# A change to a kernel

A Trainium2 kernel in raw Bass. Each change is traced through the code before it is run; then its result is given, and at the end why.

## The inputs

The reference program's inputs, by name, type and shape:

~~~text
x: float32 [16, 128, 256]
ctx_1024: float32 [16, 128, 256]
L0_attn_rkv_w: float32 [1536, 256]
L0_attn_out_w: float32 [256, 512]
L0_attn_time_decay: float32 [256]
L0_attn_time_first: float32 [256]
L0_attn_time_decay_rev: float32 [256]
L0_attn_time_first_rev: float32 [256]
L0_xattn_Wq: float32 [256, 256]
L0_xattn_bq: float32 [256]
L0_xattn_Wk: float32 [256, 256]
L0_xattn_bk: float32 [256]
L0_xattn_Wv: float32 [256, 256]
L0_xattn_bv: float32 [256]
L0_xattn_Wo: float32 [256, 256]
L0_xattn_bo: float32 [256]
L0_ffn_w_q: float32 [1024, 256]
L0_ffn_w_k: float32 [256, 256]
L0_ffn_w_v: float32 [256, 256]
L0_ffn_w_o: float32 [256, 1024]
L0_ffn_g1: float32 [256]
L0_ffn_g2: float32 [256]
L0_ffn_w_gate: float32 [8, 256]
L0_ffn_w1: float32 [8, 896, 256]
L0_ffn_w3: float32 [8, 896, 256]
L0_ffn_w2: float32 [8, 256, 896]
~~~

## The kernel

This version passes the check below. Parts that the changes do not touch are left out, as marked.

~~~python
from contextlib import ExitStack
import numpy as np
import concourse.bass as bass
from concourse import mybir
F32 = mybir.dt.float32
I32 = mybir.dt.int32
BF16 = mybir.dt.bfloat16
ALU = mybir.AluOpType
ACT = mybir.ActivationFunctionType
AX = mybir.AxisListType
P = 128
B, S, D = 16, 128, 256
TOK = B * S
DC = D // P
# ... lines 15 to 21 left out
E, FFN = 8, 896
# ... lines 23 to 29 stand in the diff
JOB = TILES * P
MAGIC = 12582912.0
# ... lines 32 to 37 left out
class Steps:
    def __init__(self, eng, sem):
        self.eng, self.sem, self.start, self.base, self.at = eng, sem, 0, 0, 0
    def did(self, ins):
        ins.then_inc(self.sem, 1)
        self.at += 1
    def wait(self):
        self.eng.wait_ge(self.sem, self.base + self.at)
    def turn(self, i, per):
        self.base, self.at = self.start + i * per, 0
    def done(self, turns, per):
        assert self.at == per, f"{self.at} steps a turn, not {per}"
        self.start += turns * per
        self.base, self.at = self.start, 0
# ... lines 52 to 57 left out
class Shared:
    def __init__(self, nc, t, out, top):
        self.nc, self.t, self.out, self.top = nc, t, out, top
# ... lines 61 to 70 stand in the diff
        self.normed_d = dram("normed_d", (TOK, D))
        self.expert_d = dram("expert_d", (SORTED, D))
        self.banks = top.enter_context(nc.psum_tensor("banks", [P, 8, 512], F32))
        self.consts = self.buffer(top, "consts", [C_END])
        self.ident = self.consts[:, C_ID:C_ID + P]
        self.magic = self.buffer(top, "magic", [1])
        self.minus_half = self.buffer(top, "minus_half", [4])
        self.logits = self.buffer(top, "logits", [B, E])
        self.ident16 = self.buffer(top, "ident16", [P], BF16)
# ... lines 80 to 86 left out
        self.attend_loads = self.semaphore("attend_loads")
        self.cross_inputs = ExitStack()
        self.cross_w = [self.buffer(self.cross_inputs, n, [DC, D]) for n in ("w_q", "w_k", "w_v", "w_o")]
        self.bqk = self.buffer(self.cross_inputs, "bqk", [2 * DC])
        self.bias_rows = self.buffer(self.cross_inputs, "bias_rows", [2, D])
# ... lines 92 to 97 stand in the diff
        self.x_turned = [self.buffer(self.mix_inputs, f"x_turned{d}", [DC, TOK]) for d in range(2)]
# ... lines 99 to 103 left out
        self.s_fill = self.semaphore("s_fill")
        self.s_held = self.semaphore("s_held")
    def semaphore(self, name):
        return self.top.enter_context(self.nc.semaphore(name))
    def buffer(self, stack, name, shape, dt=F32):
        return stack.enter_context(self.nc.sbuf_tensor(name, [P] + shape, dt))
    def begin(self, sp, stage):
        sp.sem_inc(self.begins[stage], 1)
    def load_mix_inputs(self, sp):
        t = self.t
        for src, dst in ((t["rkv_t"], self.w_rkv), (t["x_fwd_t"], self.x_turned[0]), (t["x_bwd_t"], self.x_turned[1]),
                         (t["out_t"], self.w_out)):
            sp.dma_start(dst[:, :, :], src.rearrange("(c p) n -> p c n", p=P)).then_inc(self.mix_loads, 16)
    def load_cross_weights(self, sp):
        t = self.t
        for n, dst in zip(("wq", "wk", "wv", "wo"), self.cross_w):
            sp.dma_start(dst[:, :, :], t[n].rearrange("(c p) n -> p c n", p=P)).then_inc(self.cross_loads, 16)
# ... lines 121 to 123 left out
    def load_cross_rows(self, sp, j, n):
# ... lines 125 to 150 stand in the diff
    pool_clipped = k.semaphore("pool_clipped")
# ... lines 152 to 246 stand in the diff
            for a in range(DVE_TILES):
                last = dve.tensor_scalar(level[j][:, a, :], level[j][:, a, :], stat[j][:, LOW, a:a + 1],
                                         stat[j][:, HIGH, a:a + 1], ALU.max, ALU.min)
            last.then_inc(clipped, 1)
        dve.tensor_copy(k.ident16[:, :], k.ident).then_inc(k.s_fill, 1)
# ... lines 252 to 258 stand in the diff
            for a in range(TILES):
# ... lines 260 to 282 stand in the diff
                last = pool.tensor_scalar(level[j][:, a, :], level[j][:, a, :], stat[j][:, LOW, a:a + 1],
                                          stat[j][:, HIGH, a:a + 1], ALU.max, ALU.min)
            last.then_inc(pool_clipped, 1)
# ... lines 286 to 302 stand in the diff
                    pe.wait_ge(bank_read, n * BANKS_JOB + b + 1)
# ... lines 304 to 316 stand in the diff
def mix_stage(k):
    nc, t, banks = k.nc, k.t, k.banks
# ... lines 319 to 357 left out
    def in_groups(emit, eng, st=None, per=None):
# ... lines 359 to 371 left out
    def sync(sp):
# ... lines 373 to 375 left out
        def element(g, more):
            if more:
                sp.wait_ge(mix_var, g + 2)
                load_group(g + 1)
            sp.wait_ge(mix_normed, g + 1)
            sp.dma_start(k.mixed_d[bass.ds(g * GT, GT), :].rearrange("(b p) n -> p b n", p=P),
                         k.mixed[:, :, :]).then_inc(mix_stored, 16)
        sp.sem_inc(mix_stored, 16)
# ... lines 384 to 387 left out
        with sp.Fori(0, GROUPS - 1) as g:
            element(g, True)
# ... lines 390 to 395 stand in the diff
    def tensor(pe):
        pe.wait_ge(small_loads, 32)
        pe.wait_ge(k.mix_loads, 16 * 4)
        def project(g, u, n, wait=True):
# ... lines 400 to 417 left out
        def step(u, n, g, is_first, is_last):
            if u < 2 or not is_last:
                project(g + (u + 2) // UNITS, (u + 2) % UNITS, n + 2)
            if u == 1 and not is_first:
                project_out(g - 1)
# ... lines 423 to 426 left out
    def scalar(act):
        st = k.steps["act"]
        def begin(u, n):
# ... lines 430 to 442 left out
        def step(u, n, g, is_first, is_last):
            if u < 2 or not is_last:
                begin((u + 2) % UNITS, n + 2)
# ... lines 446 to 452 left out
    def gpsimd(pool):
        st = k.steps["pool"]
# ... lines 455 to 473 left out
        def scale(g):
            pool.wait_ge(mix_var, g + 2)
            pool.tensor_tensor(ln_scale[:, :], ln_eps[:, :], k.minus_half[:, 0:GB], ALU.pow).then_inc(mix_scale, 1)
        def step(u, n, g, is_first, is_last):
            if u < 3 or not is_last:
                new_parts((u + 1) % UNITS, n + 1)
            add_old(u, n)
            if u == 2 and not is_first:
                scale(g - 1)
# ... lines 483 to 489 left out
    def vector(dve):
        st = k.steps["dve"]
# ... lines 492 to 516 left out
        def finish(u, n):
# ... lines 518 to 525 left out
            to = y[:, u, :, :] if u < DC else y[:, u, :, ::-1]
# ... lines 527 to 550 left out
        def step(u, n, g, is_first, is_last):
            scans(u, n)
            if u < 2 or not is_last:
                gaps((u + 2) % UNITS, n + 2)
            if u == 3 and not is_first:
                norm_rows(g - 1)
            if u == 1 and not is_first:
                dve.wait_ge(mix_out, g)
            if u or not is_first:
                finish((u - 1) % UNITS, n - 1)
            if u == 2 and not is_first:
                norm(g - 1)
# ... lines 563 to 580 left out
def norm_stats(k, dve, st, stats, mean, eps, rows):
    st.did(dve.bn_stats(stats, rows))
    st.wait()
    dve.sem_inc(k.s_held, 1)
# ... lines 585 to 587 left out
def cross_stage(k):
    nc, t, banks = k.nc, k.t, k.banks
# ... lines 590 to 595 stand in the diff
        spread = [k.buffer(own, f"spread{h}", [HALF, S]) for h in range(2)]
# ... lines 597 to 604 left out
        joined = [k.buffer(own, f"joined{j}", [D]) for j in range(2)]
# ... lines 606 to 611 stand in the diff
    qk_read = k.semaphore("qk_read")
# ... lines 613 to 623 left out
    heads_turned = k.semaphore("heads_turned")
    heads_t_ready = k.semaphore("heads_t_ready")
# ... lines 626 to 629 left out
    k.cross_stored = [k.semaphore(f"cross_stored{j}") for j in range(2)]
    LOADS = 7
    TURNS = B // 2
# ... lines 633 to 665 stand in the diff
        pe.sem_inc(scores_ready, 2)
        pe.sem_inc(probs_turned, 4)
        def front(j, n, i, begin=False):
            pe.wait_ge(rows_in[j], 32 * i + 32)
            if not begin:
                pe.wait_ge(heads_t_ready, n)
# ... lines 672 to 692 left out
        def scores(j, h, n, begin=False):
# ... lines 694 to 718 left out
                last.then_inc(heads_summed, 1)
        def turn_heads(j, n, more):
            pe.wait_ge(heads_ready, n + 2)
            pe.wait_ge(x_t_ready, n + 1 + more)
            for c in range(DC):
                last = pe.transpose(banks[:, TURN, c * P:(c + 1) * P],
                                    heads[j][:, HALF * c:HALF * (c + 1), :].rearrange("p h d -> p (h d)"), k.ident)
            last.then_inc(heads_turned, 1)
        def join(j, n, more):
            pe.wait_ge(heads_t_ready, n + 2)
            pe.wait_ge(v_read, n + 1 + more)
# ... lines 730 to 762 stand in the diff
                               bias=bqk[:, DC + c:DC + c + 1])
            for c in range(DC):
                last = act.activation(q_t[j][:, c, :], banks[:, QK, c * P:(c + 1) * P], ACT.Identity,
                                      bias=bqk[:, c:c + 1])
            last.then_inc(qk_read, 1)
        def soften(h, n):
            act.wait_ge(scores_read, 2 * n + h + 1)
            act.activation(probs[h][:, :, :], probs[h][:, :, :], ACT.Exp, scale=float(XK) ** -0.5).then_inc(exp_ready, 1)
        def collect(h, n):
            for m in range(2):
                act.wait_ge(probs_turned, 4 * n + 2 * h + m + 5)
                act.copy(probs_t[h][:, 4 * m:4 * m + 4, :], banks[:, PROBS_T + m, :].rearrange(
                    "p (a s) -> p a s", a=4)).then_inc(probs_t_ready, 1)
        def back(j, n):
# ... lines 777 to 796 stand in the diff
        head_mask = k.consts[:, C_HEAD:C_HEAD + HALF]
# ... lines 798 to 802 left out
        def add_bias(j, n, i, begin=False):
            pool.wait_ge(rows_in[j], 32 * i + 32)
            if not begin:
                pool.wait_ge(joined_read, n)
            pool.tensor_tensor(x_bias[j][:, :], x_in[j][:, :], bias_rows[:, 1, :], ALU.add).then_inc(bias_added, 1)
# ... lines 808 to 820 stand in the diff
        in_steps(step, pool)
        scale(1, B - 1)
    def vector(dve):
        st = k.steps["dve"]
        def take_values(j, n):
            dve.wait_ge(v_ready, n + 1)
            dve.tensor_tensor(v_ones[j][:, :, 0:XK], banks[:, V, 0:D].rearrange("p (h d) -> p h d", h=XH),
                              bias_rows[:, 0, :].rearrange("p (h d) -> p h d", h=XH), ALU.add).then_inc(v_read, 1)
        def peaks(h, n):
# ... lines 830 to 834 left out
            dve.tensor_tensor(probs[h][:, :, :], chunk, wide(peak[h][:, :], S), ALU.subtract).then_inc(scores_read, 1)
# ... lines 836 to 842 left out
        def join(j, n, i):
# ... lines 844 to 848 left out
            dve.wait_ge(cross_scale, n + 1)
# ... lines 850 to 861 stand in the diff
        dve.wait_ge(k.cross_loads, 16 * LOADS)
        dve.sem_inc(joined_read, 1)
# ... lines 864 to 873 stand in the diff
def attend_stage(k):
    nc, t, banks = k.nc, k.t, k.banks
# ... lines 876 to 880 left out
    k.expert_loads = k.semaphore("expert_loads")
# ... lines 882 to 913 left out
    LOADS, TURNS = 6, B // 2
    TURN, Q, KV, PROBS_T, Q_T = 0, 1, 3, 4, 6
    MAX, MIN, SCALE, INV, BASE, LOW, HIGH, TMP = range(8)
    HALF_HD = HD // 2
    def in_steps(emit, eng, st=None, per=None):
        emit(0, 0, -1, False, 2)
        if st:
            st.done(1, st.at)
        with eng.Fori(0, TURNS - 2) as i:
            if st:
                st.turn(i, per)
            for j in (1, 0):
                emit(j, 2 * i + 2 - j, i, True, 2)
        if st:
            st.done(TURNS - 2, per)
        for j, n, more in ((1, B - 3, 2), (0, B - 2, 1), (1, B - 1, 0)):
            emit(j, n, (n - 1) // 2, True, more)
    def sync(sp):
        k.begin(sp, "attend")
        def load(dst, sem, n):
            sp.dma_start(dst[:, :], k.crossed_d[bass.ds(n * S, S), :]).then_inc(sem, 16)
        def load_row(j, n, begin=False):
# ... lines 936 to 938 left out
        def load_expert(j, n, i):
# ... lines 940 to 946 stand in the diff
            for src, dst in ((hidden, k.hidden_d), (normed, k.normed_d)):
                sp.dma_start(dst[bass.ds(n * S, S), :], src[j][:, :]).then_inc(attend_stored[j], 16)
            if res:
                load(row_res[j], res_loaded[j], n + 2)
            if rows:
                load_row(1 - j, n + 5)
        sp.dma_start(k.level_steps[:, :, :], k.steps_d.rearrange("m p a -> p m a")).then_inc(k.expert_loads, 16)
        for j in range(2):
            sp.sem_inc(attend_stored[j], 32)
# ... lines 956 to 976 left out
        def project(n, begin=False):
# ... lines 978 to 1062 left out
    def scalar(act):
        act.wait_ge(k.begins["attend"], 1)
        act.wait_ge(k.attend_loads, 16 * LOADS)
        def take_x(n):
            act.wait_ge(s["xn_turned"], n + 1)
            act.copy(xn_t[:, :, :], banks[:, TURN, 0:D].rearrange("p (c s) -> p c s", c=DC)).then_inc(s["xn_t_ready"], 1)
        def round_kv(j, n):
            act.wait_ge(s["kv_scaled"], n + 1)
            for a in range(2 * KVH):
                last = act.activation(kvq[j][:, a, :], banks[:, KV, a * HD:(a + 1) * HD], ACT.Identity,
                                      bias=k.magic[:, :], scale=kv_stat[:, INV, a:a + 1])
# ... lines 1074 to 1105 left out
        def step(j, n, i, prev, more):
            if more:
                take_x(n + 1)
            soften(n)
            if more:
                round_kv(1 - j, n + 1)
            take_probs(n)
            if more:
                take_q(n + 1)
            take_outputs(n)
            if prev:
                take_hn(n - 1)
            if more:
                take_k(n + 1)
            if prev:
                take_logits(n - 1)
# ... lines 1122 to 1128 left out
    def gpsimd(pool):
# ... lines 1130 to 1134 left out
        def scale(a, name, n):
            pool.wait_ge(s[name + "_var"], n + 1)
            pool.tensor_tensor(rms[a][:, 2:3], rms[a][:, 1:2], k.minus_half[:, 0:1], ALU.pow).then_inc(s[name + "_scale"], 1)
        def step(j, n, i, prev, more):
            pool.wait_ge(s["share_ready"], n + 1)
            pool.tensor_tensor(probs[:, :, :], probs[:, :, :], wide(share[:, :], S), ALU.mult).then_inc(s["probs_ready"], 1)
            if more:
                rotate(n + 1)
            if prev:
                scale(1, "hn", n - 1)
            if more == 2:
                scale(0, "xn", n + 2)
# ... lines 1147 to 1152 left out
        st = k.steps["dve"]
# ... lines 1154 to 1247 left out
        def step(j, n, i, prev, more):
            mask_scores(n)
            if more:
                kv_stats(n + 1)
            shares(n)
            if more:
                rotate_q(n + 1)
                kv_finish(1 - j, n + 1)
            if prev:
                h_stats(1 - j, n - 1, i)
            if more == 2:
                x_stats(j, n + 2, i + 2 - j)
            if prev:
                h_norm(1 - j, n - 1)
            if more == 2:
                x_norm(j, n + 2)
# ... lines 1264 to 1277 left out
    nc, t, banks = k.nc, k.t, k.banks
# ... lines 1279 to 1283 left out
        both = k.buffer(own, "both", [B, E])
# ... lines 1285 to 1290 left out
        before = k.buffer(own, "before", [E, B])
# ... lines 1292 to 1331 left out
        st = k.steps["dve"]
        iota = each(k.consts[:, C_IOTA:C_IOTA + E], B)
        def step(ins):
            st.did(ins)
            st.wait()
# ... lines 1337 to 1348 left out
        step(dve.scalar_tensor_tensor(out=other[:, :, :], in0=chosen[0][:, :, :], scalar=LOWEST, in1=less[:, :, :],
                                      op0=ALU.mult, op1=ALU.add))
# ... lines 1351 to 1369 left out
        step(dve.scalar_tensor_tensor(out=a[:, SHIFT, :], in0=a[:, BEGIN, :], scalar=float(ROWS), in1=before[:, :, 0],
                                      op0=ALU.mult, op1=ALU.subtract))
# ... lines 1372 to 1379 left out
        step(dve.scalar_tensor_tensor(out=lane[:, :, :], in0=block_of[:, :, :], scalar=-float(ROWS), in1=sums[:, :, :],
                                      op0=ALU.mult, op1=ALU.add))
# ... lines 1382 to 1395 left out
def experts_stage(k):
    nc, t, banks = k.nc, k.t, k.banks
# ... lines 1398 to 1424 left out
    UP, TURN, Y = 0, 4, 6
    TURNS = BLOCKS // 2
    assert BLOCKS % 2
    AHEAD = 4
    def in_steps(emit, eng):
        emit(0, 0, 0, False, 2)
        with eng.Fori(0, TURNS - 1) as i:
            for j in (1, 0):
                emit(j, 2 * i + 2 - j, i, True, 2)
        emit(1, BLOCKS - 2, TURNS - 1, True, 1)
        emit(0, BLOCKS - 1, TURNS - 1, True, 0)
# ... lines 1436 to 1441 left out
        def store(j, n):
            sp.wait_ge(y_ready, n + 3)
            sp.dma_start(k.expert_d[bass.ds(n * ROWS, ROWS), :], y[j][:, :]).then_inc(expert_stored[j], 16)
# ... lines 1445 to 1479 left out
        def step(j, n, i, prev, more):
            expert = expert_of(n)
            last_expert = expert_of(n - 1) if prev else None
            pe.wait_ge(parts_ready, n + 1)
            for f in range(FC):
                up_product(j, n, f, expert)
                if prev:
                    down_product(1 - j, n - 1, f, last_expert)
                if more and f == 1:
                    turn(1 - j, n + 1, i + 1 if prev else 0)
# ... lines 1490 to 1498 left out
    def scalar(act):
# ... lines 1500 to 1506 left out
        def first_chunk(j, n, f):
            act.wait_ge(up_summed, FC * n + f + 1)
            at, _ = bank(j, f)
            for m in range(2):
                last = act.activation(chunk[slot(j, f)][:, m, :], banks[:, at, m * D:m * D + ROWS], ACT.Copy,
                                      scale=steps[j][:, m, f * DC:f * DC + 1])
# ... lines 1513 to 1520 left out
        def step(j, n, i, prev, more):
            for f in range(FC):
                first_chunk(j, n, f)
                if f:
                    soften(j, n, f - 1)
                if more and f == 2:
                    take_rows(1 - j, n + 1)
            soften(j, n, FC - 1)
            if prev:
                take_y(1 - j, n - 1, i)
# ... lines 1531 to 1536 left out
    def vector(dve):
        def second_chunk(j, n, f):
# ... lines 1539 to 1541 left out
            at, _ = bank(j, f)
# ... lines 1543 to 1550 left out
        def step(j, n, i, prev, more):
            for f in range(FC):
                second_chunk(j, n, f)
                if f:
                    multiply(j, n, f - 1)
            multiply(j, n, FC - 1)
# ... lines 1557 to 1559 left out
        def gather(j, n, begin=False):
# ... lines 1561 to 1567 left out
        def split(j, n, begin=False):
# ... lines 1569 to 1578 left out
        def step(j, n, i, prev, more):
            if more == 2:
                gather(j, n + 2)
            if more:
                split(1 - j, n + 1, not prev)
# ... lines 1584 to 1590 left out
def finish_stage(k):
    nc, t = k.nc, k.t
    GROUP = 4
    N_GROUPS = B // GROUP
    with ExitStack() as own:
# ... lines 1596 to 1601 left out
        scale = k.buffer(own, "finish_scale", [GROUP])
# ... lines 1603 to 1606 left out
    finish_scale = k.semaphore("finish_scale")
# ... lines 1608 to 1634 left out
    def vector(dve):
        st = k.steps["dve"]
# ... lines 1637 to 1641 left out
        for g in range(N_GROUPS):
            tiles = range(GROUP * g, GROUP * (g + 1))
# ... lines 1644 to 1671 left out
def decoder_layer(nc, t, out):
    with ExitStack() as top:
        k = Shared(nc, t, out, top)
        stages = [stage(k) for stage in STAGES]
        steps = {eng: k.semaphore(f"{eng}_steps") for eng in ("dve", "act", "pool")}
# ... lines 1677 to 1726 left out
def laid_out(x, ctx_1024, L0_attn_rkv_w, L0_attn_out_w, L0_attn_time_decay, L0_attn_time_first,
# ... lines 1728 to 1730 left out
    def columns(*vectors):
        return np.concatenate([v.reshape(-1, P) for v in vectors]).T
    qkv = np.concatenate([L0_ffn_w_q, L0_ffn_w_k, L0_ffn_w_v])
    tiles = [qkv.reshape(-1, P, DC, P).transpose(1, 2, 0, 3).reshape(P, -1, P),
# ... lines 1735 to 1744 stand in the diff
        "x_fwd_t": x.reshape(TOK, D).T,
        "x_bwd_t": x[:, ::-1].reshape(TOK, D).T,
        "ctx_t": ctx_1024.reshape(TOK, D).T,
# ... lines 1748 to 1770 left out
~~~

## The check

Each version is built for the chip and then run in the instruction-level simulator with its race detector on. The run must end, and the outputs must be finite and agree with the reference within bounds. A version can fail by a data race, a semaphore race, a deadlock, NaN or inf, wrong values, a read of memory that it has not written, or a refusal by the build. The simulator fills memory that was never written with NaN and refuses most reads of bytes that still belong to an earlier tile.

## Change 1, to the kernel above

~~~diff
--- before.py
+++ after.py
@@ -23,7 +23,8 @@
 FC = FFN // P
 LEVELS = 15.0
 TILES = 14
-JOBS = 27
+NUMBERS = 3 + E
+WHOLES = 2 * E
 ROWS = P
 BLOCKS = (2 * TOK + E * (ROWS - 1)) // ROWS
 SORTED = BLOCKS * ROWS
@@ -61,10 +62,9 @@
         self.steps = {}
         def dram(name, shape, dt=F32):
             return nc.dram_tensor(name, shape, dt, kind="Internal").ap()
-        self.attend_w_d = dram("attend_w_d", (3, P, JOB))
-        self.levels_d = dram("levels_d", (2 * E, P, JOB), BF16)
-        self.steps_d = dram("steps_d", (2 * E, P, TILES))
-        self.down_d = dram("down_d", (E, P, JOB))
+        self.numbers_d = dram("numbers_d", (NUMBERS, P, JOB))
+        self.levels_d = dram("levels_d", (WHOLES, P, JOB), BF16)
+        self.steps_d = dram("steps_d", (WHOLES, P, TILES))
         self.mixed_d = dram("mixed_d", (TOK, D))
         self.crossed_d = dram("crossed_d", (TOK, D))
         self.hidden_d = dram("hidden_d", (TOK, D))
@@ -92,6 +92,8 @@
         self.x_in = [self.buffer(self.cross_inputs, f"x_in{j}", [D]) for j in range(2)]
         self.ctx_t = [self.buffer(self.cross_inputs, f"ctx_t{j}", [DC, S]) for j in range(2)]
         self.mixed = self.buffer(self.cross_inputs, "mixed", [GB, D])
+        self.whole_raw = [self.buffer(self.cross_inputs, f"whole_raw{j}", [TILES, P]) for j in range(2)]
+        self.whole_in = [self.semaphore(f"whole_in{j}") for j in range(2)]
         self.cross_loads = self.semaphore("cross_loads")
         self.rows_in = [self.semaphore(f"rows_in{j}") for j in range(2)]
         self.mix_inputs = ExitStack()
@@ -125,26 +127,42 @@
         sp.dma_start(self.x_in[j][:, :], self.mixed_d[bass.ds(n * S, S), :]).then_inc(self.rows_in[j], 16)
         sp.dma_start(self.ctx_t[j][:, :, :], self.t["ctx_t"].rearrange("(c p) n -> p c n", p=P)[
             :, :, bass.ds(n * S, S)]).then_inc(self.rows_in[j], 16)
+    def load_whole(self, sp, j, n):
+        sp.dma_start(self.whole_raw[j][:, :, :], self.t["weight_jobs"][bass.ds(NUMBERS + n, 1)].rearrange(
+            "o p (a b) -> (o p) a b", a=TILES)).then_inc(self.whole_in[j], 16)
     def load_attend_weights(self, sp):
         t = self.t
         for m in range(3):
             sp.dma_start(self.attend_w[:, TILES * m:TILES * (m + 1), :],
-                         self.attend_w_d[m].rearrange("p (a b) -> p a b", a=TILES)).then_inc(self.attend_loads, 16)
+                         self.numbers_d[m].rearrange("p (a b) -> p a b", a=TILES)).then_inc(self.attend_loads, 16)
         sp.dma_start(self.gate_w[:, :, :], t["gate_t"].rearrange("(c p) e -> p c e", p=P)).then_inc(self.attend_loads, 16)
         for m in range(2):
             sp.dma_start(self.gains[:, m, :], t["rows"][2 + m:3 + m, :].to_broadcast([P, D])).then_inc(self.attend_loads, 16)
+MAX, MIN, SCALE, INV, BASE, LOW, HIGH, TMP = range(8)
+def group_steps(dve, st, a, groups):
+    def step(ins):
+        st.did(ins)
+        st.wait()
+    dve.tensor_reduce(a[:, MAX, :], groups, AX.X, ALU.max)
+    step(dve.tensor_reduce(a[:, MIN, :], groups, AX.X, ALU.min))
+    step(dve.tensor_tensor(a[:, TMP, :], a[:, MAX, :], a[:, MIN, :], ALU.subtract))
+    step(dve.tensor_scalar(a[:, SCALE, :], a[:, TMP, :], 1e-5, 1.0 / LEVELS, ALU.max, ALU.mult))
+    step(dve.reciprocal(a[:, INV, :], a[:, SCALE, :]))
+    step(dve.scalar_tensor_tensor(out=a[:, TMP, :], in0=a[:, MIN, :], scalar=-1.0, in1=a[:, INV, :],
+                                  op0=ALU.mult, op1=ALU.mult))
+    step(dve.tensor_scalar(a[:, BASE, :], a[:, TMP, :], MAGIC, MAGIC, ALU.add, ALU.subtract))
+    step(dve.tensor_scalar(a[:, TMP, :], a[:, BASE, :], 0.0, LEVELS, ALU.max, ALU.min))
+    step(dve.tensor_scalar(a[:, LOW, :], a[:, TMP, :], -1.0, MAGIC, ALU.mult, ALU.add))
+    return dve.tensor_scalar(a[:, HIGH, :], a[:, LOW, :], LEVELS, None, ALU.add)
 def prep_stage(k):
     nc, t, banks = k.nc, k.t, k.banks
     with ExitStack() as own:
         raw = [k.buffer(own, f"raw{j}", [TILES, P]) for j in range(3)]
         level = [k.buffer(own, f"level{j}", [TILES, P]) for j in range(3)]
         turned = [k.buffer(own, f"turned{j}", [TILES, P]) for j in range(3)]
-        level16 = [k.buffer(own, f"level16_{j}", [TILES, P], BF16) for j in range(2)]
-        turned16 = [k.buffer(own, f"turned16_{j}", [TILES, P], BF16) for j in range(2)]
         stat = [k.buffer(own, f"stat{j}", [8, TILES]) for j in range(3)]
     raw_in = [k.semaphore(f"raw_in{j}") for j in range(3)]
     stored = [k.semaphore(f"stored{j}") for j in range(3)]
-    step_stored = [k.semaphore(f"step_stored{j}") for j in range(2)]
     scale_ready = k.semaphore("scale_ready")
     rounded = k.semaphore("rounded")
     clipped = k.semaphore("clipped")
@@ -152,95 +170,55 @@
     tiles_turned = k.semaphore("tiles_turned")
     bank_read = k.semaphore("bank_read")
     dequantised = k.semaphore("dequantised")
-    TURNS, BANKS_JOB = JOBS // 3, 4
+    TURNS, BANKS_JOB = NUMBERS // 3 - 1, 4
     DVE_TILES = 12
-    MAX, MIN, SCALE, INV, BASE, LOW, HIGH, TMP = range(8)
     def in_pipeline(emit, eng, st=None, per=None):
-        for j in range(3):
-            emit(j, j, 0, 3, False)
-        if st:
-            st.done(1, per)
-        with eng.Fori(0, TURNS - 2) as i:
+        with eng.Fori(0, TURNS) as i:
             if st:
                 st.turn(i, per)
             for j in range(3):
-                emit(j, 3 * i + 3 + j, i + 1, 3, j < 2)
+                emit(j, 3 * i + j, i, 3)
         if st:
-            st.done(TURNS - 2, per)
-        for j in range(3):
-            emit(j, JOBS - 3 + j, TURNS - 1, 2 - j, j < 2)
+            st.done(TURNS, per)
+        for n in range(3 * TURNS, NUMBERS):
+            emit(n % 3, n, n // 3, NUMBERS - 1 - n)
     def sync(sp):
         def load(j, n):
             sp.dma_start(raw[j][:, :, :], t["weight_jobs"][bass.ds(n, 1)].rearrange(
                 "o p (a b) -> (o p) a b", a=TILES)).then_inc(raw_in[j], 16)
-        def store(j, n, i):
+        def store(j, n):
             sp.wait_ge(bank_read, (n + 2) * BANKS_JOB)
-            if isinstance(i, int) and i == 0:
-                src, dst = turned[j], k.attend_w_d[j:j + 1]
-            elif j < 2:
-                src, dst = turned16[j], k.levels_d[bass.ds(2 * i - 2 + j, 1)]
-            else:
-                src, dst = turned[j], k.down_d[bass.ds(i - 1, 1)]
-            sp.dma_start(dst.rearrange("o p (a b) -> (o p) a b", a=TILES), src[:, :, :]).then_inc(stored[j], 16)
-        def element(j, n, i, more=True, begin=False):
-            sp.wait_ge(rounded, n + 1)
-            if more:
+            sp.dma_start(k.numbers_d[bass.ds(n, 1)].rearrange("o p (a b) -> (o p) a b", a=TILES),
+                         turned[j][:, :, :]).then_inc(stored[j], 16)
+        def element(j, n, more=True, begin=False):
+            if more:
+                sp.wait_ge(rounded, n + 1)
                 load(j, n + 3)
-            if j < 2 and not (isinstance(i, int) and i == 0):
-                sp.dma_start(k.steps_d[bass.ds(2 * i - 2 + j, 1)].rearrange("o p a -> (o p) a"),
-                             stat[j][:, SCALE, :]).then_inc(step_stored[j], 16)
             if not begin:
-                store((j + 1) % 3, n - 2, i if j == 2 else i - 1)
+                store((j + 1) % 3, n - 2)
         for j in range(3):
             load(j, j)
             sp.sem_inc(stored[j], 16)
-            if j < 2:
-                sp.sem_inc(step_stored[j], 32)
-        for j in range(3):
-            element(j, j, 0, begin=(j < 2))
-        for j in range(3):
-            element(j, 3 + j, 1)
+        for n in range(2):
+            element(n, n, begin=True)
         k.load_mix_inputs(sp)
         k.load_cross_weights(sp)
-        with sp.Fori(2, TURNS - 1) as i:
-            for j in range(3):
-                element(j, 3 * i + j, i)
+        with sp.Fori(0, TURNS) as i:
+            for d in range(3):
+                element((2 + d) % 3, 3 * i + 2 + d)
+        for n in range(3 * TURNS + 2, NUMBERS):
+            element(n % 3, n, more=False)
+        for n in range(NUMBERS - 2, NUMBERS):
+            store(n % 3, n)
         for j in range(3):
-            element(j, JOBS - 3 + j, TURNS - 1, more=False)
-        for j in (1, 2):
-            store(j, JOBS - 3 + j, TURNS - 1)
-        for j in range(3):
-            sp.wait_ge(stored[j], 16 * (TURNS + 1))
-        for j in range(2):
-            sp.wait_ge(step_stored[j], 16 * (TURNS + 1))
+            sp.wait_ge(stored[j], 16 * (1 + len(range(j, NUMBERS, 3))))
     def vector(dve):
         st = k.steps["dve"]
         def steps_of(j, n, i):
-            a = stat[j]
             dve.wait_ge(raw_in[j], 16 * i + 16)
             dve.wait_ge(dequantised, n + 1)
-            if j < 2:
-                dve.wait_ge(step_stored[j], 16 * i + 16)
-            dve.tensor_reduce(a[:, MAX, :], raw[j][:, :, :], AX.X, ALU.max)
-            st.did(dve.tensor_reduce(a[:, MIN, :], raw[j][:, :, :], AX.X, ALU.min))
-            st.wait()
-            st.did(dve.tensor_tensor(a[:, TMP, :], a[:, MAX, :], a[:, MIN, :], ALU.subtract))
-            st.wait()
-            st.did(dve.tensor_scalar(a[:, SCALE, :], a[:, TMP, :], 1e-5, 1.0 / LEVELS, ALU.max, ALU.mult))
-            st.wait()
-            st.did(dve.reciprocal(a[:, INV, :], a[:, SCALE, :]))
-            st.wait()
-            st.did(dve.scalar_tensor_tensor(out=a[:, TMP, :], in0=a[:, MIN, :], scalar=-1.0,
-                                            in1=a[:, INV, :], op0=ALU.mult, op1=ALU.mult))
-            st.wait()
-            st.did(dve.tensor_scalar(a[:, BASE, :], a[:, TMP, :], MAGIC, MAGIC, ALU.add, ALU.subtract))
-            st.wait()
-            st.did(dve.tensor_scalar(a[:, TMP, :], a[:, BASE, :], 0.0, LEVELS, ALU.max, ALU.min))
-            st.wait()
-            st.did(dve.tensor_scalar(a[:, LOW, :], a[:, TMP, :], -1.0, MAGIC, ALU.mult, ALU.add))
-            st.wait()
-            dve.tensor_scalar(a[:, HIGH, :], a[:, LOW, :], LEVELS, None, ALU.add).then_inc(scale_ready, 1)
-        def element(j, n, i, more, whole):
+            group_steps(dve, st, stat[j], raw[j][:, :, :]).then_inc(scale_ready, 1)
+        def element(j, n, i, more):
             if more:
                 steps_of((j + 1) % 3, n + 1, i + (j + 1) // 3)
             dve.wait_ge(rounded, n + 1)
@@ -252,7 +230,7 @@
         steps_of(0, 0, 0)
         st.done(1, 8)
         in_pipeline(element, dve, st, 24)
-        st.done(1, 16)
+        st.done(1, st.at)
     def scalar(act):
         def round_levels(j, n):
             act.wait_ge(scale_ready, n + 1)
@@ -260,23 +238,22 @@
                 last = act.activation(level[j][:, a, :], raw[j][:, a, :], ACT.Identity, bias=k.magic[:, :],
                                       scale=stat[j][:, INV, a:a + 1])
             last.then_inc(rounded, 1)
-        def take_tiles(j, n, i, whole):
+        def take_tiles(j, n, i):
             act.wait_ge(stored[j], 16 * i + 16)
-            to = turned16[j] if whole else turned[j]
             for b in range(BANKS_JOB):
                 tiles = min(4, TILES - 4 * b)
                 act.wait_ge(tiles_turned, n * BANKS_JOB + b + 1)
-                act.copy(to[:, 4 * b:4 * b + tiles, :],
+                act.copy(turned[j][:, 4 * b:4 * b + tiles, :],
                          banks[:, 4 * (j % 2) + b, 0:tiles * P].rearrange("p (a b) -> p a b", a=tiles)).then_inc(bank_read, 1)
-        def element(j, n, i, more, whole):
+        def element(j, n, i, more):
             if more > 1:
                 round_levels((j + 2) % 3, n + 2)
-            take_tiles(j, n, i, whole)
+            take_tiles(j, n, i)
         round_levels(0, 0)
         round_levels(1, 1)
         in_pipeline(element, act)
     def gpsimd(pool):
-        def element(j, n, i, more, whole):
+        def element(j, n, i, more):
             pool.wait_ge(rounded, n + 1)
             pool.sem_inc(k.s_held, 1)
             for a in range(DVE_TILES, TILES):
@@ -286,17 +263,14 @@
             pool.wait_ge(clipped, n + 1)
             pool.wait_ge(pool_clipped, n + 1)
             pool.sem_inc(k.s_held, 1)
-            if whole:
-                last = pool.tensor_scalar(level16[j][:, :, :], level[j][:, :, :], -MAGIC, None, ALU.add)
-            else:
-                for a in range(TILES):
-                    last = pool.tensor_scalar(level[j][:, a, :], level[j][:, a, :], -MAGIC,
-                                              stat[j][:, SCALE, a:a + 1], ALU.add, ALU.mult)
+            for a in range(TILES):
+                last = pool.tensor_scalar(level[j][:, a, :], level[j][:, a, :], -MAGIC,
+                                          stat[j][:, SCALE, a:a + 1], ALU.add, ALU.mult)
             last.then_inc(dequantised, 1)
         pool.sem_inc(dequantised, 3)
         in_pipeline(element, pool)
     def tensor(pe):
-        def element(j, n, i, more, whole):
+        def element(j, n, i, more):
             pe.wait_ge(dequantised, n + 4)
             for b in range(BANKS_JOB):
                 if j == 0:
@@ -304,13 +278,8 @@
                 if j == 2:
                     pe.wait_ge(bank_read, (n - 1) * BANKS_JOB + b + 1)
                 for a in range(min(4, TILES - 4 * b)):
-                    to = banks[:, 4 * (j % 2) + b, a * P:(a + 1) * P]
-                    if whole:
-                        last = pe.matmul(to, level16[j][:, 4 * b + a, :], k.ident16[:, :], start=True, stop=True)
-                    else:
-                        last = pe.transpose(to, level[j][:, 4 * b + a, :], k.ident)
+                    last = pe.transpose(banks[:, 4 * (j % 2) + b, a * P:(a + 1) * P], level[j][:, 4 * b + a, :], k.ident)
                 last.then_inc(tiles_turned, 1)
-        pe.wait_ge(k.s_fill, 3)
         pe.sem_inc(bank_read, BANKS_JOB)
         in_pipeline(element, pe)
     return sync, tensor, vector, scalar, gpsimd
@@ -390,6 +359,7 @@
         sp.wait_ge(mix_stored, 32)
         for j in range(2):
             k.load_cross_rows(sp, j, j)
+            k.load_whole(sp, j, j)
         element(GROUPS - 1, False)
         k.begin(sp, "cross")
         sp.wait_ge(mix_stored, 16 * GROUPS + 16)
@@ -590,6 +560,10 @@
     (wq, wk, wv, wo), bqk, bias_rows, x_in, ctx_t = k.cross_w, k.bqk, k.bias_rows, k.x_in, k.ctx_t
     rows_in = k.rows_in
     with ExitStack() as own:
+        level = [k.buffer(own, f"whole_level{j}", [TILES, P]) for j in range(2)]
+        whole = [k.buffer(own, f"whole{j}", [TILES, P], BF16) for j in range(2)]
+        whole_t = [k.buffer(own, f"whole_t{j}", [TILES, P], BF16) for j in range(2)]
+        stat = [k.buffer(own, f"whole_stat{j}", [8, TILES]) for j in range(2)]
         x_t = [k.buffer(own, f"x_t{j}", [DC, S]) for j in range(2)]
         q_t = [k.buffer(own, f"q_t{j}", [DC, S]) for j in range(2)]
         k_t = [k.buffer(own, f"k_t{j}", [DC, S]) for j in range(2)]
@@ -606,6 +580,20 @@
         ln = [k.buffer(own, f"cross_ln{j}", [12]) for j in range(2)]
         crossed = [k.buffer(own, f"crossed{j}", [D]) for j in range(2)]
     k.cross_inputs.close()
+    raw, raw_in = k.whole_raw, k.whole_in
+    scale_ready = k.semaphore("whole_scale_ready")
+    rounded = k.semaphore("whole_rounded")
+    clipped = k.semaphore("whole_clipped")
+    pool_clipped = k.semaphore("whole_pool_clipped")
+    whole_ready = k.semaphore("whole_ready")
+    whole_turned = k.semaphore("whole_turned")
+    whole_read = k.semaphore("whole_read")
+    whole_stored = [k.semaphore(f"whole_stored{j}") for j in range(2)]
+    steps_stored = [k.semaphore(f"whole_steps_stored{j}") for j in range(2)]
+    assert WHOLES == B
+    DVE_TILES = 12
+    ROUNDS = TILES // 2
+    ROUND_PARTS = (range(0, 6), range(6, 11), range(11, TILES))
     x_turned = k.semaphore("cross_x_turned")
     x_t_ready = k.semaphore("x_t_ready")
     qk_ready = k.semaphore("qk_ready")
@@ -633,33 +621,54 @@
     TURN, QK, V, SCORES, PROBS_T, HEADS = 0, 1, 2, 3, 5, 7
     joined_read = k.semaphore("joined_read")
     def in_steps(emit, eng, st=None, per=None):
-        emit(0, 0, -1, False, True)
+        emit(0, 0, -1, False, 2)
         if st:
             st.done(1, st.at)
-        with eng.Fori(0, TURNS - 1) as i:
+        with eng.Fori(0, TURNS - 2) as i:
             if st:
                 st.turn(i, per)
             for j in (1, 0):
-                emit(j, 2 * i + 2 - j, i, True, True)
+                emit(j, 2 * i + 2 - j, i, True, 2)
         if st:
-            st.done(TURNS - 1, per)
-        emit(1, B - 1, TURNS - 1, True, False)
+            st.done(TURNS - 2, per)
+        for j, n, more in ((1, B - 3, 2), (0, B - 2, 1), (1, B - 1, 0)):
+            emit(j, n, (n - 1) // 2, True, more)
     def sync(sp):
-        for j in range(2):
-            sp.sem_inc(k.cross_stored[j], 16)
         def store(j, n):
             sp.wait_ge(cross_normed, n + 1)
             sp.dma_start(k.crossed_d[bass.ds(n * S, S), :], crossed[j][:, :]).then_inc(k.cross_stored[j], 16)
-        with sp.Fori(0, TURNS - 1) as i:
-            for j in range(2):
-                n = 2 * i + j
+        def store_steps(j, n):
+            sp.wait_ge(scale_ready, n + 1)
+            sp.dma_start(k.steps_d[bass.ds(n, 1)].rearrange("o p a -> (o p) a"), stat[j][:, SCALE, :]).then_inc(
+                steps_stored[j], 16)
+        def store_whole(j, n):
+            sp.wait_ge(whole_read, ROUNDS * n + ROUNDS + 1)
+            sp.dma_start(k.levels_d[bass.ds(n, 1)].rearrange("o p (a b) -> (o p) a b", a=TILES),
+                         whole_t[j][:, :, :]).then_inc(whole_stored[j], 16)
+        def step(j, n, i, prev, more):
+            if more == 2:
+                sp.wait_ge(rounded, n + 1)
+                k.load_whole(sp, j, n + 2)
                 sp.wait_ge(v_ready, n + 1)
                 sp.wait_ge(bias_added, n + 1)
                 k.load_cross_rows(sp, j, n + 2)
-                store(j, n)
+            if more:
+                store_steps(1 - j, n + 1)
+            if prev:
+                store(1 - j, n - 1)
+                store_whole(1 - j, n - 1)
         for j in range(2):
-            store(j, B - 2 + j)
+            sp.sem_inc(k.cross_stored[j], 16)
+            sp.sem_inc(whole_stored[j], 16)
+            sp.sem_inc(steps_stored[j], 16)
+        store_steps(0, 0)
+        in_steps(step, sp)
+        store(1, B - 1)
+        store_whole(1, B - 1)
+        for j in range(2):
             sp.wait_ge(k.cross_stored[j], 16 * TURNS + 16)
+            sp.wait_ge(whole_stored[j], 16 * TURNS + 16)
+            sp.wait_ge(steps_stored[j], 16 * TURNS + 16)
     def tensor(pe):
         pe.wait_ge(k.begins["cross"], 1)
         pe.wait_ge(k.cross_loads, 16 * LOADS)
@@ -730,33 +739,54 @@
             for c in range(DC):
                 last = pe.matmul(banks[:, V, 0:D], heads_t[j][:, c, :], wo[:, c, :], start=(c == 0), stop=(c == DC - 1))
             last.then_inc(joined_ready, 1)
+        def turn_whole(j, n, r):
+            if r == 0:
+                pe.wait_ge(whole_ready, n + 1)
+            pe.wait_ge(whole_read, ROUNDS * n + r + 1)
+            for a in range(2):
+                last = pe.matmul(banks[:, TURN, D + a * P:D + (a + 1) * P], whole[j][:, 2 * r + a, :], k.ident16[:, :],
+                                 start=True, stop=True)
+            last.then_inc(whole_turned, 1)
         def step(j, n, i, prev, more):
+            def tiles(r):
+                if prev:
+                    turn_whole(1 - j, n - 1, r)
             scores(j, 1, n)
+            tiles(0)
             if prev:
                 turn_heads(1 - j, n - 1, 1)
             turn_probs(0, n)
+            tiles(1)
             if prev:
                 join(1 - j, n - 1, 1)
             if more:
                 front(1 - j, n + 1, i + 1)
+            tiles(2)
             sums(j, 0, n)
+            tiles(3)
             turn_probs(1, n)
+            tiles(4)
             if more:
                 scores(1 - j, 0, n + 1)
+            tiles(5)
             sums(j, 1, n)
+            tiles(6)
         front(0, 0, 0, True)
         scores(0, 0, 0, True)
         in_steps(step, pe)
         turn_heads(1, B - 1, 0)
         join(1, B - 1, 0)
+        for r in range(ROUNDS):
+            turn_whole(1, B - 1, r)
     def scalar(act):
         act.wait_ge(k.begins["cross"], 1)
         act.wait_ge(k.cross_loads, 16 * LOADS)
         act.sem_inc(heads_t_ready, 1)
         act.sem_inc(probs_t_ready, 2)
-        def front(j, n):
+        def take_x(j, n):
             act.wait_ge(x_turned, n + 1)
             act.copy(x_t[j][:, :, :], banks[:, TURN, 0:D].rearrange("p (c s) -> p c s", c=DC)).then_inc(x_t_ready, 1)
+        def take_qk(j, n):
             act.wait_ge(qk_ready, n + 1)
             for c in range(DC):
                 act.activation(k_t[j][:, c, :], banks[:, QK, (DC + c) * P:(DC + c + 1) * P], ACT.Identity,
@@ -777,20 +807,56 @@
             act.wait_ge(heads_turned, n + 1)
             act.copy(heads_t[j][:, :, :], banks[:, TURN, 0:D].rearrange("p (c s) -> p c s", c=DC)).then_inc(
                 heads_t_ready, 1)
+        def round_part(j, n, part):
+            if part == 0:
+                act.wait_ge(scale_ready, n + 1)
+            for a in ROUND_PARTS[part]:
+                last = act.activation(level[j][:, a, :], raw[j][:, a, :], ACT.Identity, bias=k.magic[:, :],
+                                      scale=stat[j][:, INV, a:a + 1])
+            if part == 2:
+                last.then_inc(rounded, 1)
+        def take_whole(j, n, r, i):
+            if r == 0:
+                act.wait_ge(whole_stored[j], 16 * i + 16)
+            act.wait_ge(whole_turned, ROUNDS * n + r + 1)
+            act.copy(whole_t[j][:, 2 * r:2 * r + 2, :], banks[:, TURN, D:2 * D].rearrange("p (a b) -> p a b", a=2)).then_inc(
+                whole_read, 1)
         def step(j, n, i, prev, more):
+            def tiles(r):
+                if prev:
+                    take_whole(1 - j, n - 1, r, i)
+            tiles(0)
             if prev:
                 back(1 - j, n - 1)
             collect(0, n)
+            tiles(1)
             soften(1, n)
             if more:
-                front(1 - j, n + 1)
+                take_x(1 - j, n + 1)
+                round_part(1 - j, n + 1, 0)
+                take_qk(1 - j, n + 1)
+            tiles(2)
+            if more:
+                round_part(1 - j, n + 1, 1)
+            tiles(3)
             collect(1, n)
+            tiles(4)
+            if more:
+                round_part(1 - j, n + 1, 2)
+            tiles(5)
+            tiles(6)
             if more:
                 soften(0, n + 1)
-        front(0, 0)
+        act.sem_inc(whole_read, 1)
+        take_x(0, 0)
+        take_qk(0, 0)
+        for part in range(3):
+            round_part(0, 0, part)
         soften(0, 0)
         in_steps(step, act)
         back(1, B - 1)
+        for r in range(ROUNDS):
+            take_whole(1, B - 1, r, TURNS - 1)
     def gpsimd(pool):
         pool.wait_ge(k.begins["cross"], 1)
         pool.wait_ge(k.cross_loads, 16 * LOADS)
@@ -808,13 +874,27 @@
         def scale(j, n):
             pool.wait_ge(cross_var, n + 1)
             pool.tensor_tensor(ln[j][:, 9:10], ln[j][:, 8:9], k.minus_half[:, 0:1], ALU.pow).then_inc(cross_scale, 1)
+        def clip_part(j, n):
+            pool.wait_ge(rounded, n + 1)
+            pool.sem_inc(k.s_held, 1)
+            for a in range(DVE_TILES, TILES):
+                last = pool.tensor_scalar(level[j][:, a, :], level[j][:, a, :], stat[j][:, LOW, a:a + 1],
+                                          stat[j][:, HIGH, a:a + 1], ALU.max, ALU.min)
+            last.then_inc(pool_clipped, 1)
+        def make_whole(j, n):
+            pool.wait_ge(clipped, n + 1)
+            pool.wait_ge(pool_clipped, n + 1)
+            pool.sem_inc(k.s_held, 1)
+            pool.tensor_scalar(whole[j][:, :, :], level[j][:, :, :], -MAGIC, None, ALU.add).then_inc(whole_ready, 1)
         def step(j, n, i, prev, more):
+            clip_part(j, n)
             if prev:
                 scale(1 - j, n - 1)
             if more:
                 add_bias(1 - j, n + 1, i + 1, not prev)
                 spread_keys(1 - j, 0, n + 1)
                 spread_keys(1 - j, 1, n + 1)
+            make_whole(j, n)
         add_bias(0, 0, 0, True)
         for h in range(2):
             spread_keys(0, h, 0)
@@ -850,12 +930,28 @@
             dve.wait_ge(k.cross_stored[j], 16 * i + 16)
             dve.tensor_scalar(crossed[j][:, :], joined[j][:, :], ln[j][:, 6:7], ln[j][:, 9:10],
                               ALU.subtract, ALU.mult).then_inc(cross_normed, 1)
+        def steps_of(j, n, i, begin=False):
+            dve.wait_ge(raw_in[j], 16 * i + 16)
+            dve.wait_ge(steps_stored[j], 16 * i + 16)
+            if not begin:
+                dve.wait_ge(pool_clipped, n - 1)
+            group_steps(dve, st, stat[j], raw[j][:, :, :]).then_inc(scale_ready, 1)
+        def clip(j, n):
+            dve.wait_ge(rounded, n + 1)
+            for a in range(DVE_TILES):
+                last = dve.tensor_scalar(level[j][:, a, :], level[j][:, a, :], stat[j][:, LOW, a:a + 1],
+                                         stat[j][:, HIGH, a:a + 1], ALU.max, ALU.min)
+            last.then_inc(clipped, 1)
         def step(j, n, i, prev, more):
             peaks(1, n)
             if prev:
                 join(1 - j, n - 1, i)
+            clip(j, n)
             if more:
                 take_values(1 - j, n + 1)
+            if more == 2:
+                steps_of(j, n + 2, i + 2 - j)
+            if more:
                 peaks(0, n + 1)
             normalise(j, n)
         dve.wait_ge(k.begins["cross"], 1)
@@ -864,10 +960,12 @@
         dve.sem_inc(heads_ready, 1)
         for j in range(2):
             dve.memset(v_ones[j][:, :, XK:XK + 1], 1.0)
+        steps_of(0, 0, 0, True)
         take_values(0, 0)
         peaks(0, 0)
-        st.done(1, 1)
-        in_steps(step, dve, st, 2 * 5)
+        steps_of(1, 1, 0, True)
+        st.done(1, st.at)
+        in_steps(step, dve, st, 2 * (5 + 8))
         join(1, B - 1, TURNS - 1)
         st.done(1, st.at)
     return sync, tensor, vector, scalar, gpsimd
@@ -940,7 +1038,7 @@
             sp.dma_start(k.levels[:, bass.ds(n, 1), :].rearrange("p o a -> p (o a)"),
                          k.levels_d[bass.ds(n, 1)].rearrange("o p a -> (o p) a")).then_inc(k.expert_loads, 16)
             sp.dma_start(k.down[:, bass.ds(n, 1), :].rearrange("p o a -> p (o a)"),
-                         k.down_d[bass.ds(i, 1), :, j * (JOB // 2):(j + 1) * (JOB // 2)].rearrange("o p a -> (o p) a")).then_inc(k.expert_loads, 16)
+                         k.numbers_d[bass.ds(i + 3, 1), :, j * (JOB // 2):(j + 1) * (JOB // 2)].rearrange("o p a -> (o p) a")).then_inc(k.expert_loads, 16)
         def element(j, n, i, rows=True, res=True):
             load_expert(j, n, i)
             sp.wait_ge(s["hn_ready"], n + 1)
@@ -1735,10 +1833,10 @@
              L0_ffn_w_o.reshape(DC, P, QH, P).transpose(1, 2, 0, 3).reshape(P, -1, P)]
     tiles.append(np.zeros((P, 3 * TILES - sum(a.shape[1] for a in tiles), P), np.float32))
     jobs = [np.concatenate(tiles, axis=1).reshape(P, 3, TILES * P).transpose(1, 0, 2)]
+    jobs.append(L0_ffn_w2.reshape(E, DC, P, FC, P).transpose(0, 2, 3, 1, 4).reshape(E, P, JOB))
     for e in range(E):
         for w in (L0_ffn_w1, L0_ffn_w3):
-            jobs.append(w[e].reshape(FC, P, DC * P).transpose(1, 0, 2).reshape(1, P, TILES * P))
-        jobs.append(L0_ffn_w2[e].reshape(DC, P, FC, P).transpose(1, 2, 0, 3).reshape(1, P, TILES * P))
+            jobs.append(w[e].reshape(FC, P, DC * P).transpose(1, 0, 2).reshape(1, P, JOB))
     arrays = {
         "constants": shape_constants(),
         "x": x.reshape(TOK, D),
~~~

### Trace

1. Hunks, in order.
- Constants: `JOBS` gives way to `NUMBERS` = 11 and `WHOLES` = 16.
- DRAM: `numbers_d`, `levels_d`, `steps_d`.
- Shared: two `whole_raw` buffers and `whole_in`, plus `load_whole`.
- `group_steps` becomes a helper.
- Prep loses the bf16 path, `step_stored` and PE's `s_fill` wait, and runs 11 jobs.
- Mix preloads whole jobs 0 and 1.
- Cross gains level, whole, whole_t and stat buffers, nine semaphores, a longer tail in `in_steps`, and work on all engines. Its tile rounds use bank TURN (0), columns D to 2D.
- Attend reads `numbers_d[i + 3]`.
- Host packing puts the down jobs after the attend jobs.

2. Job numbering. Attend jobs are 0 to 2, down jobs 3 to 10, w1/w3 jobs 11 to 26. `load_whole` takes `NUMBERS + n`, so n = 2e is w1 of expert e and 2e+1 is w3, as the old `2 * i - 2 + j` gave. The new `transpose(0, 2, 3, 1, 4)` keeps the old per-expert `(1, 2, 0, 3)` order. Values agree.

3. Prep counts. TURNS = 11 // 3 - 1 = 2, so the loop covers n = 0 to 5 and the tail n = 6 to 10 with `more` = 4, 3, 2, 1, 0. DVE makes eight `did` per `group_steps`, hence 24 per turn. The tail makes 32, closed by `st.done(1, st.at)`. Sync elements are n = 0, 1, then 2 to 7 in the loop (loading 5 to 10), then 8 to 10 without loads. Stores cover 0 to 8 inside elements, then 9 and 10. The final `stored` waits are 80, 80 and 64, for 4, 4 and 3 stores plus the credit. At n = 3, `dequantised >= 4` means job 0 is done before its stat is overwritten. All of it balances.

4. Is `ident16` safe without PE's `s_fill` wait? Prep's PE now reads only `k.ident`, after `dequantised >= 4`. That follows DVE's clip, itself behind the `ident16` copy on DVE's FIFO queue. Cross reads `ident16` a whole stage later. How the constants' load is waited on is left out.

5. Cross counts. `in_steps` emits n = 0, then six turns n = 1 to 12, then 13, 14, 15. `steps_of` takes n+2 when `more == 2`: 2 to 14 from the first step and loop, then 15 from n = 13. At n = 0, i = -1, `steps_of(0, 2, 1)` waits raw 32, the second load of slot 0. At n = 1, i = 0, `steps_of(1, 3, 1)` waits 32. At n = 12, i = 5, `steps_of(0, 14, 7)` waits 128, the eighth load. `steps_stored` has a credit of 16, so 32 means steps 0 are stored before n = 2 rewrites that stat. DVE per turn is 2 * (5 + 8), matching the added eight per step.

6. Slot reuse. Does ACT rewrite `level[1-j]` for n+1 while Pool's `make_whole(n-1)` reads it? ACT's `tiles(0)` first waits `whole_turned` for n-1, which PE raises after `whole_ready >= n`. Closed. Does `make_whole(n)` overwrite `whole[j]` while PE reads n-2? Pool waits `clipped`, DVE's clip comes after `peaks(1, n)`, and that needs `scores(j, 1, n)`, issued on PE after `tiles(6)` of the step before. MATMULs complete in program order. Closed. `whole_t`: at n = 3, i = 1, `whole_stored[0] >= 32` means job 0 is stored. At the end, i = 7 waits 128 for slot 1, which is seven stores plus the credit. Closed.

7. Can it lock? PE round r waits `whole_read >= 7n + r + 1`. The credit of 1 lets round 0 go, and each later round needs ACT's take of the round before. In ACT's order those takes sit behind `collect(0)`, `take_qk(n+1)` and `collect(1)`, each fed by PE work issued earlier than the waiting round. Sync's `store_whole(n-1)` needs take 6 in step n, which depends on no load that sync has still to issue. No cycle appears in the printed lines.

8. Operands. Pool's `make_whole` writes bf16 in SBUF from SBUF. PE multiplies bf16 by bf16 into fp32 PSUM. ACT evacuates PSUM. None breaks an engine rule. Prep releases 4 * 3584 = 14336 bytes and `whole_raw` takes 2 * 7168 = 14336, so that stage is level. Cross's total cannot be formed because buffer lines are left out.

9. Bank TURN. `turn_whole` writes `banks[:, TURN, D + a * P:...]`, which is columns 256 to 511 of bank 0. `turn_heads` writes columns 0 to 255 of the same bank, and ACT's `take_x` and `back` read them. The bytes are disjoint, and no accumulation is open there to lose bits to a `start=True`. The PSUM page of the Trainium skill says that two engines on one bank and quadrant at once collide even at disjoint columns, so ordering must go by bank.

10. Middle trip, n = 2, j = 0, i = 0. PE issues `scores(0, 1, 2)`, `tiles(0)` (job 1, round 0), then `turn_heads(1, 1, 1)`. ACT starts with `take_whole(1, 1, 0, 0)`, waiting `whole_turned >= 8` and reading bank 0, columns D to 2D. What orders PE's heads transposes after that read? `turn_heads` waits `heads_ready >= 3`, raised for DVE's heads of n = 1, and `x_t_ready >= 3`, raised by `take_x` of n = 2 in ACT's preceding step. Both can be met before round 0 is taken. The take signals `whole_read`, which PE next tests only at `tiles(1)`. So PE writes bank 0 while ACT reads bank 0, with nothing between them on all 128 partitions.

11. The same trip, further. PE's `tiles(1)` waits `whole_read >= 9`, i.e. take 0. ACT then runs `back`, reading columns 0 to D of bank 0. PE's `join`, which waits `heads_t_ready`, comes only after `tiles(1)`. `turn_probs(0, n)` stands between, with waits left out, but ACT's corresponding `collect(0)` comes after `back`, so it is no visible guard. Next, `front(n+1)` transposes into TURN right after `tiles(1)`, while ACT's take of round 1 may be reading columns D to 2D. Its printed waits, `rows_in` and `heads_t_ready`, precede that take. Its remaining lines are left out.

12. First trip at risk: n = 1, where `prev` first holds. `turn_heads(0, 0, 1)` follows round 0 of job 0 with `heads_ready >= 2` and `x_t_ready >= 2`, both produced in step 0. The gap is present from the first round, on every pass of the loop.

13. Weighing. Numbering, turn counts, slot reuse and lock order come out sound. The remaining doubts are cross's unsummed space and whether the detector judges PSUM by bank or by bytes alone. The check names bank conflicts among accesses that nothing orders, and PE's `turn_heads` against ACT's `take_whole` round 0 fits that, with `back` against `tiles(1)` a second case. The forecast is a data race on bank TURN in the cross stage; a pass would need bytes alone to count.

Verdict before the run: it fails with a data race (chance of passing: 36 in 100).

### Result

The version failed with a data race.

~~~text
PsumBankConflict: PSUM bank conflict (core 0): Activation READ(banks) and the earlier PE WRITE(banks) both use PSUM bank 0, partitions 0-31, and nothing orders them: the earlier instruction is PE instruction #382 and engine Activation is only synchronized with PE instructions through #380.
Prior Instruction I-1086 :  PE Matmult out=[dt.float32@banks_set+128:[[4096, 128], [1, 128]]] in=[dt.float32@consts_set:[[928, 128], [1, 128]], dt.float32@heads0_set+128:[[256, 128], [1, 128]]] start_tensor_calc=True stop_tensor_calc=True is_transpose=True tile_size=(128, 128) tile_position=(0, 0)  update:S[heads_turned]++1
Current Instruction I-6597 : ACT TensorCopy wait:S[whole_turned]>=R[Activation_tmp_6594] out=[dt.bfloat16@whole_t0_set:[[1792, 128], [1, 256]]] in=[dt.float32@banks_set+256:[[4096, 128], [1, 256]]]  update:S[whole_read]++1
~~~

## Trying a fix

Step 10 found it: PE #382, updating `heads_turned`, is `turn_heads`; the Activation copy at banks+256, waiting on `whole_turned`, is `take_whole`. Both use bank 0. Steps 10 and 11 leave three hand-backs unguarded; the one from `take_x` to `tiles(2)` likely rests on left-out lines, so all four get waits.

~~~diff
--- before.py
+++ after.py
@@ -730,4 +730,5 @@
             pe.wait_ge(heads_ready, n + 2)
             pe.wait_ge(x_t_ready, n + 1 + more)
+            pe.wait_ge(whole_read, ROUNDS * n + 1 + more)
             for c in range(DC):
                 last = pe.transpose(banks[:, TURN, c * P:(c + 1) * P],
@@ -744,4 +745,6 @@
                 pe.wait_ge(whole_ready, n + 1)
             pe.wait_ge(whole_read, ROUNDS * n + r + 1)
+            if r == 1:
+                pe.wait_ge(heads_t_ready, n + 2)
             for a in range(2):
                 last = pe.matmul(banks[:, TURN, D + a * P:D + (a + 1) * P], whole[j][:, 2 * r + a, :], k.ident16[:, :],
@@ -760,6 +763,8 @@
             if prev:
                 join(1 - j, n - 1, 1)
+                pe.wait_ge(whole_read, ROUNDS * (n - 1) + 3)
             if more:
                 front(1 - j, n + 1, i + 1)
+                pe.wait_ge(x_t_ready, n + 2)
             tiles(2)
             sums(j, 0, n)
~~~

PE and ACT use bank 0 in one shared order, and each PE write now waits for the ACT read before it. In `turn_heads` the count is 7n + 2 inside a step and 7 * 15 + 1 = 106 at the end. Every awaited read needs only PE work issued earlier, so no new cycle appears, and no space is added. The remaining risk is a later fault in the cross or attend stage that the early stop hid. Chance of passing: 84 in 100.

The patched version passed the check.

The run confirms the race is cured in the simulator; the patched version was not run on a chip. No wait was tested alone. The one before `tiles(2)` was a guess at left-out `front` lines and may repeat one there. "needs only PE work issued earlier" is false: `take_whole` round 0 also waits `whole_stored`, for a store that sync issued earlier. Given up, among other overlaps: the heads transposes overlapping the take of round 0.

## Why change 1 failed

The deciding rule, on the PSUM page of the Trainium skill, is that a TensorE write and a ScalarE read of one bank and quadrant need an order even at disjoint columns.

Before the change ACT's reads of bank TURN were the copy of x in its `front`, which the change renames `take_x`, and the one in `back`. PE's `turn_heads` waited `x_t_ready` and PE's `front` waited `heads_t_ready`, so each followed the other's read. The change added `take_whole` as a third read, and `turn_heads` got no wait for it.

On a chip the harm comes when the accesses overlap: PSUM_COLLISION is raised and the read can return wrong data.

The trace in hindsight. The forecast before the first run was right, by the reported cause: step 10 found the missing order and step 12 placed it from n = 1.

Step 1: "nine semaphores" is false; nine names hold eleven, as `whole_stored` and `steps_stored` have two each. Step 11: `front` "right after `tiles(1)`" is false; `join(1 - j, n - 1, 1)` stands between. Step 13: "The check names bank conflicts" is false; the printed check names data races and does not mention PSUM banks.

The first result settles that the detector judges by bank, and that the build, space included, reached simulation. Step 11's further pairs, `back` with `tiles(1)` and `front` with the round 1 take, were not reported; the patched version orders both. Step 6 leans on left-out `peaks` lines, step 11 on those of `turn_probs` and `front`.

To carry over. When new matmuls are put into unused columns of a PSUM bank that already has another user, check by bank and quadrant that every PE write there is ordered, directly or through other waits, against each access by another engine, including the old writers whose waits were not changed.
